# A change to a kernel

A Trainium2 kernel in raw Bass. Each change is traced through the code before it is run; then its result is given, and at the end why.

## The inputs

From the reference program:

~~~python
kernel_name = 'mk_decoder_preln_d1_seqx_r4_f136d1'
~~~

The reference program's inputs, by name, type and shape:

~~~text
x: float32 [4, 512, 256]
ctx_1024: float32 [4, 512, 256]
L0_attn_W_in: float32 [768, 256]
L0_attn_conv_w: float32 [384, 1, 4]
L0_attn_conv_b: float32 [384]
L0_attn_W_g: float32 [768, 384]
L0_attn_b_g: float32 [768]
L0_attn_forget_base: float32 [384]
L0_attn_W_out: float32 [256, 384]
L0_xattn_wq: float32 [256, 256]
L0_xattn_bq: float32 [256]
L0_xattn_wk: float32 [256, 256]
L0_xattn_bk: float32 [256]
L0_xattn_wv: float32 [256, 256]
L0_xattn_bv: float32 [256]
L0_xattn_wo: float32 [256, 256]
L0_xattn_bo: float32 [256]
L0_xattn_pos_bias: float32 [512, 512]
L0_xattn_gamma: float32 [256]
L0_xattn_beta: float32 [256]
L0_xattn_w1: float32 [256, 1024]
L0_xattn_b1: float32 [1024]
L0_xattn_w2: float32 [1024, 256]
L0_xattn_b2: float32 [256]
L0_ffn_wqkv: float32 [2, 256, 1536]
L0_ffn_q_scale: float32 [2, 64]
L0_ffn_k_scale: float32 [2, 64]
L0_ffn_wo: float32 [2, 512, 256]
L0_ffn_ln_g: float32 [2, 256]
L0_ffn_ln_b: float32 [2, 256]
L0_ffn_w1: float32 [2, 256, 1364]
L0_ffn_b1: float32 [2, 1364]
L0_ffn_w2: float32 [2, 682, 256]
L0_ffn_b2: float32 [2, 256]
~~~

## The kernel

This version passes the check below. Parts that the changes do not touch are left out, as marked.

~~~python
from contextlib import ExitStack
import concourse.bass as bass
from concourse import mybir
F32 = mybir.dt.float32
F32R = mybir.dt.float32r
ALU = mybir.AluOpType
ACT = mybir.ActivationFunctionType
AX_X = mybir.AxisListType.X
P = 128
NB, T, D = 4, 512, 256
TT = T // P
NT = NB * TT
KD = D // P
RH = 384
KR = RH // P
TAPS = 4
FH = 1024
KF = FH // P
LAYERS, HEADS, DH = 2, 8, 64
INNER = HEADS * DH
KI = INNER // P
HID = 682
KH = 6
HLAST = HID - (KH - 1) * P
WM_PIECES = 3
WM_PIECE = 356
WM_QUARTER = WM_PIECES * WM_PIECE
WIN_COLS, WG_COLS = KD * 2 * RH, KR * 2 * RH
W1_COLS, W2_COLS = KD * 2 * HID, KH * D
WM_COLS = NB * WM_QUARTER
BAND = 64
QK_SCALE = 8.0
LN_EPS = 1e-5
BETA_EPS = 1e-6
NEG = -1e30
C_CONVW, C_CONVB, C_BG, C_FB = 0, 12, 15, 21
C_BQ, C_BK, C_BV, C_B1 = 24, 26, 28, 30
NCOL = 38
L_G, L_B, L_B1A, L_B1G = 0, 2, 4, 10
NLCOL = 16
R_BO, R_GAMMA, R_BETA, R_B2 = range(4)
TQC, TQS, TKC, TKS = range(4)
def build(nc, stages, x, ctx_in, cols_in, rows_in, w_in, w_gate, w_out, wq, wk, wv, wo_x, pos_bias,
          w1_x, w2_x, lcols_in, qk_scale, rope, wqkv, wo_l, wm_l, out):
    with ExitStack() as ctx:
        def sb(name, shape, dt=F32, stack=ctx):
            return stack.enter_context(nc.sbuf_tensor(name, shape, dt))
        def signals(names):
            return [ctx.enter_context(nc.semaphore(n)) for n in names.split()]
        bank = [ctx.enter_context(nc.psum_tensor(f"bank{i}", [P, 512], F32)) for i in range(8)]
        stream = sb("stream", [P, NT, D])
        cols = sb("cols", [P, NCOL])
        ident = sb("ident", [P, P])
        minus_half = sb("minus_half", [P, 2 * HEADS])
        mask = sb("mask", [P, 2 * P])
        stats = sb("stats", [P, TT, 12])
        mean_var = sb("mean_var", [P, TT, 2])
        var_eps = sb("var_eps", [P, TT])
        rstd = sb("rstd", [P, TT])
        normed = sb("normed", [P, TT, D])
        t_hi = sb("t_hi", [P, KD, T], F32R)
        t_lo = sb("t_lo", [P, KD, T], F32R)
        lcols = sb("lcols", [P, LAYERS, NLCOL])
        inner = sb("inner", [P, NT, D])
        w_stage = sb("w_stage", [P, KD * 3 * INNER])
        st_scan = ExitStack()
        scanned = sb("scanned", [P, KR, T], stack=st_scan)
        st_scan.close()
        wo_sb = sb("wo_sb", [P, KI, D])
        qk_scale_sb = sb("qk_scale_sb", [P, LAYERS, 2, DH])
        rope_sb = sb("rope_sb", [P, 4, TT, DH])
        st12 = ExitStack()
        w_qkv_hi = sb("w_qkv_hi", [P, 3, KD, D], F32R, stack=st12)
        w_qkv_lo = sb("w_qkv_lo", [P, 3, KD, D], F32R, stack=st12)
        w_o = sb("w_o", [P, KD, D], stack=st12)
        st_in = ExitStack()
        w_in_hi = sb("w_in_hi", [P, KD, 2 * RH], F32R, stack=st_in)
        w_in_lo = sb("w_in_lo", [P, KD, 2 * RH], F32R, stack=st_in)
        w_gate_hi = sb("w_gate_hi", [P, KR, 2 * RH], F32R, stack=st_in)
        w_gate_lo = sb("w_gate_lo", [P, KR, 2 * RH], F32R, stack=st_in)
        st_in.close()
        emb = sb("emb", [P, NT, D], stack=st12)
        ew_t = sb("ew_t", [P, TT, T], stack=st12)
        ek = sb("ek", [P, KD, T], stack=st12)
        ekv = sb("ekv", [P, KD, T], stack=st12)
        eq = sb("eq", [P, KD, T], stack=st12)
        ew_stat = sb("ew_stat", [P, TT, 2], stack=st12)
        minus_bq = sb("minus_bq", [P, KD], stack=st12)
        kstat = sb("kstat", [P, KD, 3], stack=st12)
        st_bias = ExitStack()
        ew = sb("ew", [P, TT, T], stack=st_bias)
        st_bias.close()
        w_1_lo = sb("w_1_lo", [P, KD, FH], F32R, stack=st12)
        w_1_hi = sb("w_1_hi", [P, KD, FH], F32R, stack=st12)
        w_2 = sb("w_2", [P, KF, D], stack=st12)
        rows = sb("rows", [P, 4, D], stack=st12)
        st1 = ExitStack()
        w_out_sb = sb("w_out_sb", [P, KR, D], stack=st1)
        raw = sb("raw", [P, KR, TAPS - 1 + T], stack=st1)
        conv = sb("conv", [P, KR, T], stack=st1)
        conv_hi = sb("conv_hi", [P, KR, T], F32R, stack=st1)
        conv_lo = sb("conv_lo", [P, KR, T], F32R, stack=st1)
        gate_act = sb("gate_act", [P, 2, KR, T], stack=st1)
        th_in = sb("th_in", [P, KR, T], stack=st1)
        alpha = sb("alpha", [P, KR, T], stack=st1)
        beta = sb("beta", [P, KR, T], stack=st1)
        fb_tmp = sb("fb_tmp", [P, 3, KR], stack=st1)
        m4sp = sb("m4sp", [P, KR], stack=st1)
        half_bf = sb("half_bf", [P, 2 * KR], stack=st1)
        quarter = sb("quarter", [P, 1], stack=st1)
        st1.close()
        st2 = ExitStack()
        ek_tok = sb("ek_tok", [P, TT, D], stack=st2)
        ekv_tok = sb("ekv_tok", [P, TT, D], stack=st2)
        y = sb("y", [P, KD, T], stack=st2)
        mix = sb("mix", [P, TT, D], stack=st2)
        a_tok = sb("a_tok", [P, TT, D], stack=st2)
        a_hi = sb("a_hi", [P, KD, T], F32R, stack=st2)
        a_lo = sb("a_lo", [P, KD, T], F32R, stack=st2)
        a_b2 = sb("a_b2", [P, TT, D], stack=st2)
        ff = sb("ff", [P, KF, T], stack=st2)
        mixed_out = sb("mixed_out", [P, TT, D], stack=st2)
        lstats = sb("lstats", [P, 2, TT, 6], stack=st2)
        lmv = sb("lmv", [P, 2, TT, 2], stack=st2)
        lveps = sb("lveps", [P, 2, TT], stack=st2)
        lrstd = sb("lrstd", [P, 2, TT], stack=st2)
        st2.close()
        st12.close()
        wqkv_hi = sb("wqkv_hi", [P, KD, 3 * INNER], F32R)
        wqkv_lo = sb("wqkv_lo", [P, KD, 3 * INNER], F32R)
        x_hi = sb("x_hi", [P, KD * (T + 1)], F32R)
        x_lo = sb("x_lo", [P, KD * (T + 1)], F32R)
        x_tile = sb("x_tile", [P, 2, D])
        rope_l = sb("rope_l", [P, 4, TT, DH])
        squares = sb("squares", [P, 2, INNER])
        rot = sb("rot", [P, 4, INNER])
        wm_hi = sb("wm_hi", [P, WM_COLS], F32R)
        wm_lo = sb("wm_lo", [P, WM_COLS], F32R)
        q_tok = sb("q_tok", [P, 2, INNER])
        k_tok = sb("k_tok", [P, 2, INNER])
        norms = sb("norms", [P, 3, 2 * HEADS])
        q_rnorm = sb("q_rnorm", [P, 4, HEADS])
        row_max = sb("row_max", [P, 2, HEADS])
        row_bias = sb("row_bias", [P, 2, HEADS])
        row_sum = sb("row_sum", [P, 2, HEADS])
        row_rsum = sb("row_rsum", [P, HEADS])
        v_tok = sb("v_tok", [P, TT, INNER])
        last_hi = sb("last_hi", [P, T], F32R)
        last_lo = sb("last_lo", [P, T], F32R)
        shifted = sb("shifted", [P, TT, P])
        q_heads = sb("q_heads", [P, HEADS, P])
        h_t = sb("h_t", [P, KD, T])
        st_att = ExitStack()
        k_t = sb("k_t", [P, KI, T], stack=st_att)
        scores = sb("scores", [P, 2, 2, 2 * P], stack=st_att)
        probs = sb("probs", [P, 2, 2, 2 * P], stack=st_att)
        probs_t = sb("probs_t", [P, 2, 4, P], stack=st_att)
        o_tok = sb("o_tok", [P, INNER], stack=st_att)
        o_t = sb("o_t", [P, KI, P], stack=st_att)
        st_att.close()
        hidden = sb("hidden", [P, 2, T])
        hidden_hi = sb("hidden_hi", [P, KH - 1, T], F32R)
        hidden_lo = sb("hidden_lo", [P, KH - 1, T], F32R)
        (x0_in, xr_in, col_in, w1s_in, wg_in, wor_in, aft_in, ctx_sem, pos_in, mlp_in, rows_sem) = signals(
            "x0_in xr_in col_in w1s_in wg_in wor_in aft_in ctx_sem pos_in mlp_in rows_sem")
        (pool_ready, fb_step, fb_vec, ready_consts) = signals("pool_ready fb_step fb_vec ready_consts")
        (n_stats, n_aggr, n_eps, n_rstd, n_norm) = signals("n_stats n_aggr n_eps n_rstd n_norm")
        (a_tp, a_tp_out, a_full, a_thf, a_th, a_gelu, a_exp, a_sq, a_beta, a_raw, a_tap0, a_tap, a_conv,
         a_xs0, a_xs, a_scan, a_gh, a_o, a_res) = signals(
            "a_tp a_tp_out a_full a_thf a_th a_gelu a_exp a_sq a_beta a_raw a_tap0 a_tap a_conv "
            "a_xs0 a_xs a_scan a_gh a_o a_res")
        (e_band, e_max, e_neg, e_exp, e_tp, e_tp_out) = signals("e_band e_max e_neg e_exp e_tp e_tp_out")
        (b_emb, b_embo, b_tp, b_tp_out, b_full, b_kmax, b_kbias, b_ek, b_ekv, b_eq, b_tk, b_tk_out, b_aft, b_den,
         b_rec, b_y, b_o, b_mix, b_ta, b_ta_out, b_relu, b_f1, b_ab2, b_f2, b_sum, b_res) = signals(
            "b_emb b_embo b_tp b_tp_out b_full b_kmax b_kbias b_ek b_ekv b_eq b_tk b_tk_out b_aft b_den b_rec "
            "b_y b_o b_mix b_ta b_ta_out b_relu b_f1 b_ab2 b_f2 b_sum b_res")
        (l_stats, l_aggr, l_eps, l_rstd, l_mid, a_out, l_out) = signals(
            "l_stats l_aggr l_eps l_rstd l_mid a_out l_out")
        (n_inner, b_x2, out_sum) = signals("n_inner b_x2 out_sum")
        (c_zero, c_tab, c_lcols, c_xs, c_xt, c_xt_out, c_p, c_sq, c_v, c_ss, c_clip, c_rn, c_rq, c_rope, c_add,
         c_kn, c_t, c_kt, c_qe, c_qo, c_qk, c_tt, c_nb, c_ex, c_pt, c_pt_out, c_pv, c_ri, c_on, c_ot, c_ot_out,
         c_wo, c_res) = signals(
            "c_zero c_tab c_lcols c_xs c_xt c_xt_out c_p c_sq c_v c_ss c_clip c_rn c_rq c_rope c_add c_kn c_t "
            "c_kt c_qe c_qo c_qk c_tt c_nb c_ex c_pt c_pt_out c_pv c_ri c_on c_ot c_ot_out c_wo c_res")
        (d_shift, d_stats, d_aggr, d_eps, d_rstd, d_norm, d_tp, d_tp_out, d_w1, d_gelu, d_act, d_w2, d_res0) = signals(
            "d_shift d_stats d_aggr d_eps d_rstd d_norm d_tp d_tp_out d_w1 d_gelu d_act d_w2 d_res0")
        (rope_in, wqkv_in, wo_in, wm_in, wq_hi, wq_lo, wm_copied, wm_split, c_xt_lo, d_full, d_in_hi, d_in_lo,
         d_hi) = signals(
            "rope_in wqkv_in wo_in wm_in wq_hi wq_lo wm_copied wm_split c_xt_lo d_full d_in_hi d_in_lo d_hi")
        (out_sem,) = signals("out_sem")
        (win_hi, win_lo, wg_hi, wg_split, wx_in, wx_hi, wx_lo, ctx_last, a_tp_lo, a_conv_hi, a_conv_lo, b_tp_lo,
         b_ta_lo) = signals(
            "win_hi win_lo wg_hi wg_split wx_in wx_hi wx_lo ctx_last a_tp_lo a_conv_hi a_conv_lo b_tp_lo b_ta_lo")
        w_raw = inner[:, :, :].rearrange("p n d -> p (n d)")
        C_ZERO = 6
        tiles = lambda b: bass.ts(b, TT) if not isinstance(b, int) else slice(b * TT, (b + 1) * TT)
        block = ctx.enter_context(nc.Block())
        xv = x.rearrange("b (t p) d -> p (b t) d", p=P)
        ov = out.rearrange("b (t p) d -> p (b t) d", p=P)
        cv = ctx_in.rearrange("b (t p) d -> p (b t) d", p=P)
        def wait_alone(engine, sem, value):
            engine.wait_ge(sem, value)
            if not isinstance(value, int):
                engine.nop(nofuse=True)
        @block.sync
        def _(sp):
            sp.dma_start(stream[:, 0:TT, :], xv[:, 0:TT, :]).then_inc(x0_in, 16)
            sp.dma_start(cols[:, :], cols_in).then_inc(col_in, 16)
            sp.dma_start(w_raw[:, 0:WIN_COLS], w_in.rearrange("p k n -> p (k n)")).then_inc(w1s_in, 16)
            sp.dma_start(w_raw[:, WIN_COLS:WIN_COLS + WG_COLS], w_gate.rearrange("p k n -> p (k n)"))\
                .then_inc(wg_in, 16)
            sp.dma_start(stream[:, TT:NT, :], xv[:, TT:NT, :]).then_inc(xr_in, 16)
            sp.dma_start(w_out_sb[:, :, :], w_out).then_inc(wor_in, 16)
            sp.dma_start(ew[:, :, :], pos_bias).then_inc(pos_in, 16)
            sp.dma_start(rows[:, :, :], rows_in).then_inc(rows_sem, 16)
            sp.dma_start(w_o[:, :, :], wo_x).then_inc(aft_in, 16)
            sp.dma_start(w_2[:, :, :], w2_x).then_inc(mlp_in, 16)
            sp.dma_start(lcols[:, :, :], lcols_in).then_inc(rope_in, 16)
            sp.wait_ge(win_lo, 2 * KD)
            sp.wait_ge(wg_split, KR)
            for i, src in enumerate((wq, wk, wv)):
                sp.dma_start(w_raw[:, i * KD * D:(i + 1) * KD * D], src.rearrange("p k n -> p (k n)"))\
                    .then_inc(wx_in, 16)
            sp.dma_start(w_raw[:, 3 * KD * D:3 * KD * D + KD * FH], w1_x.rearrange("p k n -> p (k n)"))\
                .then_inc(wx_in, 16)
            sp.wait_ge(a_full, 12 * (NB - 1) + 2 * KR)
            sp.dma_start(emb[:, 0:NT - TT, :], cv[:, 0:NT - TT, :]).then_inc(ctx_sem, 16)
            sp.wait_ge(a_full, 12 * NB)
            sp.dma_start(emb[:, NT - TT:NT, :], cv[:, NT - TT:NT, :]).then_inc(ctx_last, 16)
            def load_att(l):
                sp.dma_start(w_stage[:, :], wqkv[l].rearrange("p k n -> p (k n)")).then_inc(wqkv_in, 16)
                if l:
                    sp.wait_ge(c_wo, l * NT)
                sp.dma_start(wo_sb[:, :, :], wo_l[l]).then_inc(wo_in, 16)
            def load_mlp(l, b):
                sp.dma_start(w_stage[:, 0:WM_QUARTER], wm_l[l, :, b * WM_QUARTER:(b + 1) * WM_QUARTER])\
                    .then_inc(wm_in, 16)
            def shift(l, b):
                m = l * NB + b
                sp.wait_ge(c_res, l * NT + b * TT + TT)
                sp.wait_ge(d_norm, 8 * m)
                sp.dma_start(shifted[1:P, :, :], inner[0:P - 1, b * TT:(b + 1) * TT, P:D]).then_inc(d_shift, 16)
                sp.dma_start(shifted[0:1, 1:TT, :], inner[P - 1:P, b * TT:(b + 1) * TT - 1, P:D]).then_inc(d_shift, 16)
            sp.wait_ge(a_o, 2 * NB)
            sp.dma_start(rope_sb[:, :, :, :], rope).then_inc(rope_in, 16)
            sp.dma_start(qk_scale_sb[:, :, :, :], qk_scale).then_inc(rope_in, 16)
            load_att(0)
            for l in range(LAYERS):
                sp.wait_ge(wq_lo, 2 * 3 * (l + 1))
                for b in range(NB):
                    if b:
                        sp.wait_ge(wm_split, WM_PIECES * (l * NB + b))
                    load_mlp(l, b)
                shift(l, 0)
                if l < LAYERS - 1:
                    sp.wait_ge(wm_split, WM_PIECES * NB * (l + 1))
                    load_att(l + 1)
                for b in range(1, NB):
                    shift(l, b)
            for b in range(NB):
                sp.wait_ge(out_sum, b + 1)
                sp.dma_start(ov[:, b * TT:(b + 1) * TT, :], stream[:, b * TT:(b + 1) * TT, :]).then_inc(out_sem, 16)
            sp.wait_ge(out_sem, 16 * NB)
        @block.gpsimd
        def _(pool):
            pool.memset(ident[:, :], 0.0).then_inc(pool_ready, 1)
            pool.memset(minus_half[:, :], -0.5).then_inc(pool_ready, 1)
            pool.memset(raw[:, :, 0:TAPS - 1], 0.0).then_inc(pool_ready, 1)
            pool.memset(mask[:, :], 0.0).then_inc(pool_ready, 1)
            pool.memset(quarter[:, :], 0.25 * (1.0 + BETA_EPS)).then_inc(pool_ready, 1)
            pool.wait_ge(pool_ready, 5)
            pool.affine_select(out=ident[:, :], in_=ident[:, :], compare_op=ALU.not_equal, fill=1.0, base=0,
                               pattern=[[-1, P]], channel_multiplier=1).then_inc(ready_consts, 1)
            pool.affine_select(out=mask[:, :], in_=mask[:, :], compare_op=ALU.is_ge, fill=NEG, base=P,
                               pattern=[[-1, 2 * P]], channel_multiplier=1).then_inc(pool_ready, 1)
            pool.wait_ge(pool_ready, 6)
            pool.affine_select(out=mask[:, :], in_=mask[:, :], compare_op=ALU.is_ge, fill=NEG, base=0,
                               pattern=[[1, 2 * P]], channel_multiplier=-1).then_inc(ready_consts, 1)
            def rstd_of(n):
                wait_alone(pool, n_aggr, 4 * n + 4)
                pool.tensor_scalar(var_eps[:, :], mean_var[:, :, 1], 1.0, LN_EPS, ALU.mult, ALU.add)\
                    .then_inc(n_eps, 1)
                pool.wait_ge(n_eps, n + 1)
                pool.tensor_tensor(rstd[:, :], var_eps[:, :], minus_half[:, 0:TT], ALU.pow).then_inc(n_rstd, 1)
            def round_conv(b):
                for j in range(KR):
                    wait_alone(pool, a_conv, 3 * b + j + 1)
                    pool.tensor_scalar(conv_hi[:, j, :], conv[:, j, :], 1.0, 0.0, ALU.mult, ALU.add).then_inc(a_conv_hi, 1)
            rstd_of(0)
            pool.wait_ge(wg_in, 16)
            for k in range(KR):
                raw_k = w_raw[:, WIN_COLS + k * 2 * RH:WIN_COLS + (k + 1) * 2 * RH]
                pool.tensor_scalar(w_gate_hi[:, k, :], raw_k, 1.0, 0.0, ALU.mult, ALU.add).then_inc(wg_hi, 1)
                pool.wait_ge(wg_hi, k + 1)
                pool.tensor_tensor(w_gate_lo[:, k, :], raw_k, w_gate_hi[:, k, :].bitcast(F32), ALU.subtract)\
# ... lines 296 to 308 left out
            def keep_emb(b):
                pool.wait_ge(b_emb, b + 1)
                pool.tensor_tensor(emb[:, tiles(b), :], normed[:, :, :],
                                   rows[:, R_BO:R_BO + 1, :].to_broadcast([P, TT, D]), ALU.add)\
                    .then_inc(b_embo, 1)
            def rstd_affine(i, s):
                wait_alone(pool, l_aggr, 4 * i + 4)
                pool.tensor_scalar(lveps[:, s, :], lmv[:, s, :, 1], 1.0, LN_EPS, ALU.mult, ALU.add)\
                    .then_inc(l_eps, 1)
                pool.wait_ge(l_eps, i + 1)
                pool.tensor_tensor(lrstd[:, s, :], lveps[:, s, :], minus_half[:, 0:TT], ALU.pow).then_inc(l_rstd, 1)
            def add_b2(b):
                pool.wait_ge(a_out, TT * b + TT)
                if not (isinstance(b, int) and b == 0):
                    pool.wait_ge(l_out, TT * b)
                pool.tensor_tensor(a_b2[:, :, :], a_tok[:, :, :],
                                   rows[:, R_B2:R_B2 + 1, :].to_broadcast([P, TT, D]), ALU.add).then_inc(b_ab2, 1)
            def add_out(b):
                pool.wait_ge(l_out, TT * b + TT)
                pool.tensor_tensor(stream[:, tiles(b), :], stream[:, tiles(b), :], mixed_out[:, :, :], ALU.add)\
                    .then_inc(b_x2, 1)
            pool.wait_ge(wx_in, 64)
            pieces = [(w_qkv_hi[:, i, :, :], w_qkv_lo[:, i, :, :]) for i in range(3)]
            pieces += [(w_1_hi[:, k:k + 1, h * (FH // 2):(h + 1) * (FH // 2)],
                        w_1_lo[:, k:k + 1, h * (FH // 2):(h + 1) * (FH // 2)]) for k in range(KD) for h in range(2)]
            def raw_piece(i, like):
                return w_raw[:, i * T:(i + 1) * T].rearrange("p (k n) -> p k n", k=like.shape[1])
            for i, (hi, lo) in enumerate(pieces):
                pool.tensor_scalar(hi, raw_piece(i, hi), 1.0, 0.0, ALU.mult, ALU.add).then_inc(wx_hi, 1)
            for i, (hi, lo) in enumerate(pieces[:3]):
                pool.wait_ge(wx_hi, i + 1)
                pool.tensor_tensor(lo, raw_piece(i, hi), hi.bitcast(F32), ALU.subtract).then_inc(wx_lo, 1)
            pool.wait_ge(rows_sem, 16)
            rstd_of(NB)
            keep_emb(0)
            rstd_of(NB + 1)
            keep_emb(1)
            pool.wait_ge(e_tp, TT)
            pool.wait_ge(wx_hi, len(pieces))
            for i, (hi, lo) in enumerate(pieces[3:]):
                pool.tensor_tensor(lo, raw_piece(3 + i, hi), hi.bitcast(F32), ALU.subtract).then_inc(wx_lo, 1)
            rstd_affine(0, 0)
            add_b2(0)
            def finish(b, nxt, norm2):
                if norm2:
                    rstd_of(2 * b + NB + 2)
                    keep_emb(b + 2)
                rstd_affine(2 * b + 1, 1)
                if nxt:
                    rstd_affine(2 * b + 2, 0)
                add_out(b)
                if nxt:
                    add_b2(b + 1)
                rstd_of(2 * b + NB + 3 if norm2 else b + 2 * NB)
            with pool.Fori(0, NB - 2) as b:
                finish(b, True, True)
            finish(NB - 2, True, False)
            def copy_tile(n, tile, par, batch_done):
                pool.wait_ge(b_res, batch_done)
                if not (isinstance(n, int) and n < 2):
                    wait_alone(pool, c_xt, n - 1)
                pool.tensor_copy(x_tile[:, par, :], inner[:, tile, :]).then_inc(c_xs, 1)
            def rotate(n, par):
                for i, dst in enumerate((q_tok, k_tok)):
                    pool.wait_ge(c_rope, 6 * n + 3 * i + 3)
                    if not (isinstance(n, int) and n < 2):
                        pool.wait_ge(c_t, 2 * n - 2)
                    pool.tensor_tensor(dst[:, par, :], rot[:, 2 * i, :], rot[:, 2 * i + 1, :], ALU.add)\
                        .then_inc(c_add, 1)
            def rnorm(n, w):
                pool.wait_ge(c_ss, n + 1)
                if not (isinstance(n, int) and n == 0):
                    wait_alone(pool, c_kn, n)
                pool.tensor_scalar(norms[:, 1, :], norms[:, 0, :], 1e-24, 1.0, ALU.max, ALU.mult).then_inc(c_clip, 1)
                pool.wait_ge(c_clip, n + 1)
                pool.tensor_tensor(norms[:, 2, :], norms[:, 1, :], minus_half[:, :], ALU.pow).then_inc(c_rn, 1)
                wait_alone(pool, c_rn, n + 1)
                pool.tensor_scalar(q_rnorm[:, w, :], norms[:, 2, 0:HEADS], QK_SCALE, 0.0, ALU.mult, ALU.add)\
                    .then_inc(c_rq, 1)
            def split_mlp_weights(l, b, piece):
                m = l * NB + b
                src = w_stage[:, piece * WM_PIECE:(piece + 1) * WM_PIECE]
                dst = bass.ds(b * WM_QUARTER + piece * WM_PIECE, WM_PIECE)
                wait_alone(pool, wm_in, 16 * m + 16)
                pool.tensor_copy(wm_hi[:, dst], src).then_inc(wm_copied, 1)
                pool.wait_ge(wm_copied, WM_PIECES * m + piece + 1)
                pool.tensor_tensor(wm_lo[:, dst], src, wm_hi[:, dst].bitcast(F32), ALU.subtract)\
                    .then_inc(wm_split, 1)
            def attention(n0, b, l, nxt):
                for w in range(TT):
                    if w == 0 or nxt:
                        copy_tile(n0 + w + 3, (b + (w + 3) // TT) * TT + (w + 3) % TT, (w + 3) % 2,
                                  l * NB + b + (w + 3) // TT + 1)
                    if w < 2 or nxt:
                        rotate(n0 + w + 2, w % 2)
                        rnorm(n0 + w + 2, (w + 2) % TT)
                    if w:
                        split_mlp_weights(l, b, w - 1)
            def mlp_rstd(m):
                wait_alone(pool, d_aggr, 4 * m + 4)
                pool.tensor_scalar(var_eps[:, :], mean_var[:, :, 1], 1.0, LN_EPS, ALU.mult, ALU.add)\
                    .then_inc(d_eps, 1)
                pool.wait_ge(d_eps, m + 1)
                pool.tensor_tensor(rstd[:, :], var_eps[:, :], minus_half[:, 0:TT], ALU.pow).then_inc(d_rstd, 1)
            pool.wait_ge(b_ta, KD * NB)
            pool.memset(x_hi[:, T:T + 1].bitcast(F32), 0.0).then_inc(c_zero, 1)
            pool.memset(x_lo[:, T:T + 1].bitcast(F32), 0.0).then_inc(c_zero, 1)
            copy_tile(0, 0, 0, 1)
            copy_tile(1, 1, 1, 1)
            rotate(0, 0)
            rnorm(0, 0)
            rstd_affine(2 * NB - 1, 1)
            copy_tile(2, 2, 0, 1)
            rotate(1, 1)
            rnorm(1, 1)
            add_out(NB - 1)
            pool.memset(q_heads[:, :, :], 0.0).then_inc(c_zero, 1)
            pool.wait_ge(c_zero, 3)
            pool.memset(last_hi[32:64, :].bitcast(F32), 1.0).then_inc(c_zero, 1)
            pool.wait_ge(c_zero, 4)
            pool.memset(last_lo[32:64, :].bitcast(F32), 0.0).then_inc(c_zero, 1)
            pool.wait_ge(c_zero, 5)
            pool.memset(shifted[0:1, 0, :], 0.0).then_inc(c_zero, 1)
            pool.wait_ge(c_zero, 6)
            rstd_of(3 * NB - 1)
            for l in range(LAYERS):
                n0 = l * NT
                with pool.Fori(0, NB - 1) as b:
                    attention(n0 + b * TT, b, l, True)
                attention(n0 + (NB - 1) * TT, NB - 1, l, False)
                mlp_rstd(l * NB)
                with pool.Fori(0, NB - 1) as b:
                    mlp_rstd(l * NB + b + 1)
                if l < LAYERS - 1:
                    for w in range(3):
                        copy_tile(n0 + NT + w, w, w % 2, (l + 1) * NB + 1)
                    for w in range(2):
                        rotate(n0 + NT + w, w)
                        rnorm(n0 + NT + w, w)
            for b in range(NB):
                pool.wait_ge(b_res, NB * LAYERS + b + 1)
                pool.tensor_tensor(stream[:, tiles(b), :], stream[:, tiles(b), :], inner[:, tiles(b), :], ALU.add)\
                    .then_inc(out_sum, 1)
        @block.vector
        def _(dve):
            def norm(n, b, to_inner=False):
                for t in range(TT):
                    dve.bn_stats(stats[:, t, 0:6], stream[:, b * TT + t, :]).then_inc(n_stats, 1)
                for t in range(TT):
                    wait_alone(dve, n_stats, 4 * n + t + 1)
                    dve.bn_aggr(mean_var[:, t, :], stats[:, t, 0:6]).then_inc(n_aggr, 1)
                dve.wait_ge(n_rstd, n + 1)
                for t in range(TT):
                    dst = inner[:, b * TT + t, :] if to_inner else normed[:, t, :]
                    done = n_norm if not to_inner else n_inner if t < TT - 1 else b_res
                    dve.tensor_scalar(dst, stream[:, b * TT + t, :], mean_var[:, t, 0:1],
                                      rstd[:, t:t + 1], ALU.subtract, ALU.mult).then_inc(done, 1)
            def conv_low(b, j):
                dve.wait_ge(a_conv_hi, 3 * b + j + 1)
                dve.tensor_tensor(conv_lo[:, j, :], conv[:, j, :], conv_hi[:, j, :].bitcast(F32), ALU.subtract)\
                    .then_inc(a_conv_lo, 1)
            def conv_taps(b):
                for j in range(KR):
                    dve.wait_ge(a_tap0, 3 * b + j + 1)
                    for k in range(1, TAPS):
                        ins = dve.scalar_tensor_tensor(
                            conv[:, j, :], raw[:, j, TAPS - 1 - k:TAPS - 1 - k + T],
                            cols[:, C_CONVW + TAPS * j + TAPS - 1 - k:C_CONVW + TAPS * j + TAPS - k],
                            conv[:, j, :], ALU.mult, ALU.add)
                        if k < TAPS - 1:
                            ins.then_inc(a_tap, 1)
                            dve.wait_ge(a_tap, 6 * b + 2 * j + k)
                        else:
                            ins.then_inc(a_conv, 1)
                    if j:
                        conv_low(b, j - 1)
                conv_low(b, KR - 1)
            def low_part(b, out, done):
                for c in range(KD):
                    dve.wait_ge(out, KD * b + c + 1)
                    dve.tensor_tensor(t_lo[:, c, :], bank[c][:, :], t_hi[:, c, :].bitcast(F32), ALU.subtract)\
                        .then_inc(done, 1)
            def gated_input(b, j):
                dve.wait_ge(a_th, 3 * b + j + 1)
                dve.scalar_tensor_tensor(th_in[:, j, :], th_in[:, j, :], 1.0, conv[:, j, :], ALU.add,
                                         ALU.mult).then_inc(a_xs0, 1)
            def recurrence(b):
                dve.wait_ge(a_beta, b + 1)
                for j in range(KR):
                    dve.wait_ge(a_xs0, 3 * b + j + 1)
                    dve.tensor_tensor(th_in[:, j, :], th_in[:, j, :], beta[:, j, :], ALU.mult).then_inc(a_xs, 1)
                if not (isinstance(b, int) and b == 0):
                    dve.wait_ge(a_o, 2 * b)
                for j in range(KR):
                    dve.wait_ge(a_xs, 3 * b + j + 1)
                    dve.tensor_tensor_scan(scanned[:, j, :], alpha[:, j, :], th_in[:, j, :], 0.0, ALU.mult,
                                           ALU.add).then_inc(a_scan, 1)
                dve.wait_ge(a_gelu, 3 * b + 3)
                for j in range(KR):
                    dve.wait_ge(a_scan, 3 * b + j + 1)
                    dve.tensor_tensor(scanned[:, j, :], scanned[:, j, :], gate_act[:, b % 2, j, :], ALU.mult)\
                        .then_inc(a_gh, 1)
            def residual(b):
                for h in range(2):
                    dve.wait_ge(a_o, 2 * b + h + 1)
                    t = slice(0, 2)
                    s = stream[:, bass.ds(b * TT + 2 * h, 2), :]
                    dve.tensor_tensor(s, s, bank[6 + h][:, :].rearrange("p (t d) -> p t d", t=2), ALU.add)\
                        .then_inc(a_res, 1)
            def embed(b, n):
                dve.wait_ge(a_res, 2 * b + 2)
                if isinstance(b, int) and b == 0:
                    dve.wait_ge(a_tp, 2 * NB)
                else:
                    dve.wait_ge(b_tp, 2 * b)
                    dve.wait_ge(b_embo, b)
                norm(n, b)
                dve.wait_ge(n_norm, 4 * (NB + b) + 4)
                dve.tensor_tensor(normed[:, :, :], normed[:, :, :], emb[:, tiles(b), :], ALU.add).then_inc(b_emb, 1)
            def keys_values(b):
                for m in range(KD):
                    dve.wait_ge(b_full, 6 * b + m + 1)
                    dve.tensor_reduce(kstat[:, m, 0:1], bank[2 + m][:, :], AX_X, ALU.max).then_inc(b_kmax, 1)
                for m in range(KD):
                    bk = cols[:, C_BK + m:C_BK + m + 1]
# ... lines 534 to 556 left out
            def lstat(i, s, src, done, of):
                for t in range(TT):
                    dve.wait_ge(done, of + t // 2 + 1)
                    dve.bn_stats(lstats[:, s, t, :], src[:, t, :]).then_inc(l_stats, 1)
                for t in range(TT):
                    wait_alone(dve, l_stats, 4 * i + t + 1)
                    dve.bn_aggr(lmv[:, s, t, :], lstats[:, s, t, :]).then_inc(l_aggr, 1)
# ... lines 564 to 573 left out
            def mixed(b):
                dve.wait_ge(b_embo, b + 1)
                for h in range(2):
                    dve.wait_ge(b_o, 2 * b + h + 1)
                    dve.tensor_tensor(mix[:, 2 * h:2 * h + 2, :], emb[:, bass.ds(b * TT + 2 * h, 2), :],
                                      bank[6 + h][:, :].rearrange("p (t d) -> p t d", t=2), ALU.add)\
                        .then_inc(b_mix, 1)
                lstat(2 * b, 0, mix, b_mix, 2 * b)
            def to_a(b):
                dve.wait_ge(b_ab2, b)
                dve.wait_ge(b_ta, 2 * b)
                if isinstance(b, int) and b == 0:
                    norm_affine(0, 0, mix, a_tok, 0, a_out)
                else:
                    norm_affine(2 * b, 0, mix, a_tok, 2 * b - 1, a_out)
            def add_mlp(b, h):
                dve.wait_ge(b_f2, 2 * b + h + 1)
                dve.tensor_tensor(a_b2[:, 2 * h:2 * h + 2, :], a_b2[:, 2 * h:2 * h + 2, :],
                                  bank[6 + h][:, :].rearrange("p (t d) -> p t d", t=2), ALU.add)\
                    .then_inc(b_sum, 1)
            def mlp_sum(b):
                dve.wait_ge(b_ab2, b + 1)
                for h in range(2):
                    add_mlp(b, h)
                lstat(2 * b + 1, 1, a_b2, b_sum, 2 * b)
# ... lines 599 to 657 left out
            def a_low(b):
                for c in range(KD):
                    dve.wait_ge(b_ta_out, KD * b + c + 1)
                    dve.tensor_tensor(a_lo[:, c, :], bank[c][:, :], a_hi[:, c, :].bitcast(F32), ALU.subtract)\
                        .then_inc(b_ta_lo, 1)
# ... lines 663 to 666 left out
            def mixing(b, norm2):
# ... lines 668 to 676 left out
                a_low(b + 1)
                dve.wait_ge(b_x2, b)
                norm_affine(2 * b + 1, 1, a_b2, mixed_out, 2 * b + 2, l_out)
                dve.wait_ge(b_x2, b + 1)
                norm(2 * b + NB + 3 if norm2 else b + 2 * NB, b, to_inner=True)
                if norm2:
# ... lines 683 to 698 left out
            def rope_products(n, w, i):
                src = bank[i][:, :].rearrange("p (h d) -> p h d", d=DH)
                dve.wait_ge(c_sq, 2 * n + i + 1)
                if not (isinstance(n, int) and n == 0):
                    dve.wait_ge(c_add, 2 * n - 1 + i)
                cos = rope_l[:, 2 * i, w:w + 1, :].to_broadcast([P, HEADS, DH])
                dve.tensor_tensor(rot[:, 2 * i, :].rearrange("p (h d) -> p h d", d=DH), src, cos, ALU.mult)\
                    .then_inc(c_rope, 1)
                rotated = rot[:, 2 * i + 1, :].rearrange("p (h d) -> p h d", d=DH)
                for lo, other in ((0, DH // 2), (DH // 2, 0)):
                    sin = rope_l[:, 2 * i + 1, w:w + 1, lo:lo + DH // 2].to_broadcast([P, HEADS, DH // 2])
                    dve.tensor_tensor(rotated[:, :, lo:lo + DH // 2], src[:, :, other:other + DH // 2], sin,
                                      ALU.mult).then_inc(c_rope, 1)
            def sum_squares(n):
                dve.wait_ge(c_sq, 2 * n + 2)
                dve.wait_ge(c_clip, n)
                dve.tensor_reduce(norms[:, 0, :], squares[:, :, :].rearrange("p i (h d) -> p (i h) d", d=DH), AX_X,
                                  ALU.add).then_inc(c_ss, 1)
            def norm_keys(n, par):
                dve.wait_ge(c_add, 2 * n + 2)
                dve.wait_ge(c_rn, n + 1)
                k = k_tok[:, par, :].rearrange("p (h d) -> p h d", d=DH)
                dve.tensor_tensor(k, k, norms[:, 2, HEADS:2 * HEADS].unsqueeze(2).to_broadcast([P, HEADS, DH]),
                                  ALU.mult).then_inc(c_kn, 1)
            def q_odd(n):
                dve.wait_ge(c_t, 2 * n + 2)
                dve.tensor_copy(q_heads[64:128, :, :].rearrange("p (c e) t -> p e c t", e=2)[:, 1, :, :],
                                bank[2][64:128, :].rearrange("p (c t) -> p c t", t=P)).then_inc(c_qo, 1)
            def masked(n, w, i, first=False):
# ... lines 728 to 740 left out
            def normalise(n, w):
# ... lines 742 to 744 left out
                dve.wait_ge(c_pv, 4 * n + 4)
                dve.tensor_tensor(o_tok[:, :].rearrange("p (h d) -> p h d", d=DH),
                                  bank[3][:, :].rearrange("p (h d) -> p h d", d=DH),
                                  row_rsum[:, :].unsqueeze(2).to_broadcast([P, HEADS, DH]), ALU.mult)\
                    .then_inc(c_on, 1)
            def o_transposed(n):
                dve.wait_ge(c_ot, n + 1)
                dve.tensor_copy(o_t[:, :, :].rearrange("p c t -> p (c t)"), bank[2][:, :]).then_inc(c_ot_out, 1)
            def att_residual(n, tile):
                dve.wait_ge(c_wo, n + 1)
                dve.tensor_tensor(inner[:, tile, :], inner[:, tile, :], bank[2][:, 0:D], ALU.add).then_inc(c_res, 1)
# ... lines 756 to 797 left out
            def x_low(n, w, src):
                dve.wait_ge(c_xt_out, n + 1)
                columns = slice(w * P, (w + 1) * P)
                dve.tensor_tensor(x_lo[:, :].rearrange("p (c t) -> p c t", t=T + 1)[:, :, columns],
                                  src.rearrange("p (c t) -> p c t", t=P),
                                  x_hi[:, :].bitcast(F32).rearrange("p (c t) -> p c t", t=T + 1)[:, :, columns],
                                  ALU.subtract).then_inc(c_xt_lo, 1)
            def mlp_stats(m, b, t):
                dve.wait_ge(d_shift, 32 * m + 32)
                for i, src in enumerate((inner[:, b * TT + t, 0:P], shifted[:, t, :])):
                    dve.bn_stats(stats[:, t, 6 * i:6 * i + 6], src).then_inc(d_stats, 1)
            def mlp_aggr(m):
                for t in range(TT):
                    wait_alone(dve, d_stats, 8 * m + 2 * t + 2)
                    dve.bn_aggr(mean_var[:, t, :], stats[:, t, :]).then_inc(d_aggr, 1)
            def mlp_norm(m, b):
                dve.wait_ge(d_rstd, m + 1)
                dve.wait_ge(d_tp, 2 * m)
                for t in range(TT):
                    for i, src in enumerate((inner[:, b * TT + t, 0:P], shifted[:, t, :])):
                        dve.tensor_scalar(normed[:, t, i * P:(i + 1) * P], src, mean_var[:, t, 0:1],
                                          rstd[:, t:t + 1], ALU.subtract, ALU.mult).then_inc(d_norm, 1)
            def input_low(m):
                for c in range(KD):
                    dve.wait_ge(d_in_hi, 2 * m + c + 1)
                    dve.tensor_tensor(t_lo[:, c, :], h_t[:, c, :], t_hi[:, c, :].bitcast(F32), ALU.subtract)\
                        .then_inc(d_in_lo, 1)
            def split_qkv(l, i):
                for k in range(KD):
                    part = slice(i * INNER, (i + 1) * INNER)
                    dve.wait_ge(wq_hi, 6 * l + 2 * i + k + 1)
                    dve.tensor_tensor(wqkv_lo[:, k, part], w_stage[:, :].rearrange("p (k n) -> p k n", k=KD)[:, k, part],
                                      wqkv_hi[:, k, part].bitcast(F32), ALU.subtract).then_inc(wq_lo, 1)
# ... lines 831 to 858 left out
                def low(j):
                    r = P if j < KH - 1 else HLAST
                    hi, lo = (hidden_hi[:, j, :], hidden_lo[:, j, :]) if j < KH - 1 else (last_hi, last_lo)
                    dve.wait_ge(d_hi, KH * m + j + 1)
                    dve.tensor_tensor(lo[0:r, :], hidden[0:r, j % 2, :], hi[0:r, :].bitcast(F32), ALU.subtract)\
                        .then_inc(d_act, 1)
# ... lines 865 to 904 left out
            ahead(0, 6)
            dve.wait_ge(b_x2, NB - 1)
            norm_affine(2 * NB - 1, 1, a_b2, mixed_out, 2 * NB - 1, l_out)
            for l in range(LAYERS):
                n0 = l * NT
                ahead(l, 7)
                if l == 0:
                    dve.wait_ge(c_zero, C_ZERO)
                ahead(l, 8)
                masked(n0, 0, 0)
                masked(n0, 0, 1)
                if l == 0:
                    dve.wait_ge(b_x2, NB)
                    norm(3 * NB - 1, NB - 1, to_inner=True)
                with dve.Fori(0, NB - 1) as b:
# ... lines 920 to 925 left out
        def _(act):
            def transposed_out(b):
                for c in range(KD):
                    act.wait_ge(a_tp, 2 * b + c + 1)
                    act.activation(t_hi[:, c, :], bank[c][:, :], ACT.Copy).then_inc(a_tp_out, 1)
# ... lines 931 to 939 left out
            def gelu_gate(b):
                for j in range(KR):
                    act.wait_ge(a_full, 12 * b + KR + j + 1)
                    act.activation(gate_act[:, b % 2, j, :], bank[2 + (KR + j) % 4][:, :], ACT.Gelu).then_inc(a_gelu, 1)
# ... lines 944 to 975 left out
            def betas(b):
                for j in range(KR):
                    act.wait_ge(a_exp, 3 * b + j + 1)
                    act.activation(beta[:, j, :], alpha[:, j, :], ACT.Square).then_inc(a_sq, 1)
                act.wait_ge(a_sq, 3 * b + 3)
                act.activation(beta[:, :, :], beta[:, :, :], ACT.Sqrt, bias=quarter[:, 0:1], scale=-0.25)\
                    .then_inc(a_beta, 1)
# ... lines 983 to 993 left out
            def bias_transposed(j):
                act.wait_ge(e_tp, j + 1)
                act.activation(ew_t[:, j, :], bank[6 + j % 2][:, :], ACT.Copy).then_inc(e_tp_out, 1)
            def transposed_emb(b):
                for c in range(KD):
                    act.wait_ge(b_tp, 2 * b + c + 1)
                    act.activation(t_hi[:, c, :], bank[c][:, :], ACT.Copy).then_inc(b_tp_out, 1)
            def exps(b):
                for m in range(KD):
                    act.wait_ge(b_kbias, 2 * b + m + 1)
                    act.activation(ek[:, m, :], bank[2 + m][:, :], ACT.Exp, bias=kstat[:, m, 2:3]).then_inc(b_ek, 1)
                    if m:
                        exp_q(b, 0)
            def exp_q(b, m):
                act.wait_ge(b_full, 6 * b + 4 + m + 1)
                act.activation(eq[:, m, :], bank[2 + m][:, :], ACT.Exp, bias=minus_bq[:, m:m + 1], scale=-1.0)\
                    .then_inc(b_eq, 1)
            def by_token(b):
                for i, dst in enumerate((ek_tok, ek_tok, ekv_tok, ekv_tok)):
                    h = i % 2
                    act.wait_ge(b_tk, 4 * b + i + 1)
                    act.activation(dst[:, 2 * h:2 * h + 2, :],
                                   bank[2 + (2 + i) % 4][:, :].rearrange("p (t d) -> p t d", t=2), ACT.Copy)\
                        .then_inc(b_tk_out, 1)
            def a_transposed(b):
                for c in range(KD):
                    act.wait_ge(b_ta, 2 * b + c + 1)
                    act.activation(a_hi[:, c, :], bank[c][:, :], ACT.Copy).then_inc(b_ta_out, 1)
            def mlp_x(b):
                for c in range(KF):
                    act.wait_ge(b_f1, KF * b + c + 1)
                    act.activation(ff[:, c, :], bank[2 + (2 + c) % 4][:, :], ACT.Relu,
                                   bias=cols[:, C_B1 + c:C_B1 + c + 1]).then_inc(b_relu, 1)
# ... lines 1027 to 1035 left out
            def mixing(b, norm2):
                exps(b + 1)
                a_transposed(b)
                exp_q(b + 1, 1)
                mlp_x(b)
                by_token(b + 1)
                if norm2:
                    transposed_emb(b + 2)
# ... lines 1044 to 1048 left out
            def x_transposed(n, w, src):
                act.wait_ge(c_xt, n + 1)
                act.activation(x_hi[:, :].rearrange("p (c t) -> p c t", t=T + 1)[:, :, w * P:(w + 1) * P],
                               src.rearrange("p (c t) -> p c t", t=P), ACT.Copy)\
                    .then_inc(c_xt_out, 1)
            def square(n, i):
                act.wait_ge(c_p, 3 * n + i + 1)
                act.wait_ge(c_ss, n)
                act.activation(squares[:, i, :], bank[i][:, :], ACT.Square).then_inc(c_sq, 1)
            def values(n, w):
                act.wait_ge(c_p, 3 * n + 3)
                act.activation(v_tok[:, w, :], bank[0][:, :], ACT.Copy).then_inc(c_v, 1)
            def keys(n, w):
                act.wait_ge(c_t, 2 * n + 1)
                act.activation(k_t[:, :, w * P:(w + 1) * P], bank[2][:, :].rearrange("p (c t) -> p c t", t=P),
                               ACT.Copy).then_inc(c_kt, 1)
            def q_even(n):
                act.wait_ge(c_t, 2 * n + 2)
                act.activation(q_heads[0:64, :, :].rearrange("p (c e) t -> p e c t", e=2)[:, 0, :, :],
                               bank[2][0:64, :].rearrange("p (c t) -> p c t", t=P), ACT.Copy).then_inc(c_qe, 1)
            def exps(n, w, i):
# ... lines 1070 to 1119 left out
            def mlp_input(m, l):
                for c in range(KD):
                    act.wait_ge(d_tp, 2 * m + c + 1)
                    act.activation(h_t[:, c, :], bank[c][:, :], ACT.Identity, bias=lcols[:, l, L_B + c:L_B + c + 1],
                                   scale=lcols[:, l, L_G + c:L_G + c + 1]).then_inc(d_tp_out, 1)
                for c in range(KD):
                    act.wait_ge(d_tp_out, 2 * m + c + 1)
                    act.activation(t_hi[:, c, :], h_t[:, c, :], ACT.Copy).then_inc(d_in_hi, 1)
            def round_qkv(l, i):
                act.wait_ge(wqkv_in, 16 * l + 16)
                for k in range(KD):
                    part = slice(i * INNER, (i + 1) * INNER)
                    act.activation(wqkv_hi[:, k, part], w_stage[:, :].rearrange("p (k n) -> p k n", k=KD)[:, k, part],
                                   ACT.Copy).then_inc(wq_hi, 1)
# ... lines 1134 to 1169 left out
            for step in range(6):
                ahead(0, step)
            act.wait_ge(c_zero, C_ZERO)
            for l in range(LAYERS):
                n0 = l * NT
# ... lines 1175 to 1182 left out
        def _(pe):
            def product(out, terms):
                for i, (stationary, moving) in enumerate(terms):
                    ins = pe.matmul(out, stationary, moving, start=(i == 0), stop=(i == len(terms) - 1))
                return ins
            def transpose_in(b):
                pe.wait_ge(n_norm, 4 * b + 4)
                for c in range(KD):
                    for t in range(TT):
                        ins = pe.transpose(bank[c][:, t * P:(t + 1) * P], normed[:, t, c * P:(c + 1) * P],
                                           ident[:, :])
                    ins.then_inc(a_tp, 1)
# ... lines 1195 to 1263 left out
            def transpose_emb(b):
                pe.wait_ge(b_emb, b + 1)
                for c in range(KD):
                    for t in range(TT):
                        ins = pe.transpose(bank[c][:, t * P:(t + 1) * P], normed[:, t, c * P:(c + 1) * P],
                                           ident[:, :])
                    ins.then_inc(b_tp, 1)
# ... lines 1271 to 1287 left out
            def keys_by_token(b):
                for i in range(4):
# ... lines 1290 to 1293 left out
                    if not (isinstance(b, int) and b == 0):
                        pe.wait_ge(b_relu, KF * (b - 1) + 5 + i)
                    for t in range(2):
                        for m in range(KD):
# ... lines 1298 to 1320 left out
            def transpose_a(b):
                pe.wait_ge(a_out, TT * b + TT)
                for c in range(KD):
                    for t in range(TT):
                        ins = pe.transpose(bank[c][:, t * P:(t + 1) * P], a_tok[:, t, c * P:(c + 1) * P],
                                           ident[:, :])
                    ins.then_inc(b_ta, 1)
            def mlp_up_x(b, nxt):
                pe.wait_ge(b_ta_lo, 2 * b + 2)
                for c in range(KF):
                    if c >= 4:
                        pe.wait_ge(b_relu, KF * b + c - 3)
                    elif nxt:
                        pe.wait_ge(b_ekv if c < 2 else b_eq, 2 * (b + 1) + c % 2 + 1)
                    product(bank[2 + (2 + c) % 4][:, :], [
                        (w[:, k, c * P:(c + 1) * P], a[:, k, :]) for k in range(KD)
                        for w, a in ((w_1_hi, a_hi), (w_1_hi, a_lo), (w_1_lo, a_hi))]).then_inc(b_f1, 1)
            def mlp_down_x(b, t):
                if t == 0:
                    pe.wait_ge(b_mix, 2 * b + 2)
                for k in range(KF):
                    if t == 0:
                        pe.wait_ge(b_relu, KF * b + k + 1)
                    ins = pe.matmul(bank[6 + t // 2][:, (t % 2) * D:(t % 2 + 1) * D],
                                    ff[:, k, t * P:(t + 1) * P], w_2[:, k, :], start=(k == 0), stop=(k == KF - 1))
                if t % 2:
                    ins.then_inc(b_f2, 1)
# ... lines 1348 to 1375 left out
            def transpose_x(n, par, dst, free):
                for sem, v in free:
                    pe.wait_ge(sem, v)
                pe.wait_ge(c_xs, n + 1)
                for c in range(KD):
                    ins = pe.transpose(dst[:, c * P:(c + 1) * P], x_tile[:, par, c * P:(c + 1) * P], ident[:, :])
                ins.then_inc(c_xt, 1)
            def qkv(n, w, i):
# ... lines 1384 to 1390 left out
                product(bank[i % 2][:, :], [
                    (x[:, k * T + w * P:k * T + (w + 1) * P], m[:, k, i * INNER:(i + 1) * INNER])
                    for k in range(KD)
                    for x, m in ((x_hi, wqkv_hi), (x_hi, wqkv_lo), (x_lo, wqkv_hi))]).then_inc(c_p, 1)
            def transpose_k(n, par, free):
                for sem, v in free:
                    pe.wait_ge(sem, v)
                pe.wait_ge(c_kn, n + 1)
                for c in range(KI):
                    ins = pe.transpose(bank[2][:, c * P:(c + 1) * P], k_tok[:, par, c * P:(c + 1) * P], ident[:, :])
                ins.then_inc(c_t, 1)
            def transpose_q(n, par):
                pe.wait_ge(c_kt, n + 1)
                for c in range(KI):
                    ins = pe.transpose(bank[2][:, c * P:(c + 1) * P], q_tok[:, par, c * P:(c + 1) * P], ident[:, :])
                ins.then_inc(c_t, 1)
            def score(n, w, i):
# ... lines 1408 to 1414 left out
                for e in range(2):
                    nk = (w + 1) * P - k0
                    ins = pe.matmul(bank[6 + i % 2][:, e * 2 * P:e * 2 * P + nk], q_heads[:, 2 * i + e, :],
                                    k_t[:, i, k0:(w + 1) * P], start=True, stop=True)
                ins.then_inc(c_qk, 1)
# ... lines 1420 to 1443 left out
            def transpose_o(n, free):
                for sem, v in free:
                    pe.wait_ge(sem, v)
                pe.wait_ge(c_on, n + 1)
                for c in range(KI):
                    ins = pe.transpose(bank[2][:, c * P:(c + 1) * P], o_tok[:, c * P:(c + 1) * P], ident[:, :])
                ins.then_inc(c_ot, 1)
            def project_o(n):
                pe.wait_ge(c_ot_out, n + 1)
                for k in range(KI):
                    ins = pe.matmul(bank[2][:, 0:D], o_t[:, k, :], wo_sb[:, k, :], start=(k == 0), stop=(k == KI - 1))
                ins.then_inc(c_wo, 1)
            def attention(n0, l, nxt):
# ... lines 1457 to 1497 left out
            def transpose_mlp(m):
                pe.wait_ge(d_norm, 8 * m + 8)
                for c in range(KD):
                    for t in range(TT):
                        ins = pe.transpose(bank[c][:, t * P:(t + 1) * P], normed[:, t, c * P:(c + 1) * P],
                                           ident[:, :])
                    ins.then_inc(d_tp, 1)
# ... lines 1505 to 1587 left out
def _chunks(w):
    k, n = w.shape
    return w.reshape(k // P, P, n).transpose(1, 0, 2)
def _columns(v):
    return v.reshape(-1, P).T
def kernel(**inputs):
# ... lines 1594 to 1605 left out
    def hid_columns(v):
        full = np.zeros((KH * P,), f32)
        full[:HID] = v
        return _columns(full)
# ... lines 1610 to 1644 left out
    for name, v in named.items():
        v = np.ascontiguousarray(v)
        arrays[f"in_{name}_dram"] = v
        args.append(nc.dram_tensor(f"in_{name}_dram", v.shape, mybir.dt.from_np(v.dtype), kind="ExternalInput").ap())
    args.append(nc.dram_tensor("out_0_dram", (NB, T, D), F32, kind="ExternalOutput").ap())
# ... lines 1650 to 1652 left out
STAGES = 3
~~~

## The check

Each version is built for the chip and then run in the instruction-level simulator with its race detector on. The run must end, and the outputs must be finite and agree with the reference within bounds. A version can fail by a data race, a semaphore race, a deadlock, NaN or inf, wrong values, a read of memory that it has not written, or a refusal by the build. The simulator fills memory that was never written with NaN and refuses most reads of bytes that still belong to an earlier tile.

## Change 1, to the kernel above

~~~diff
--- before.py
+++ after.py
@@ -415,13 +415,7 @@
             pool.memset(x_lo[:, T:T + 1].bitcast(F32), 0.0).then_inc(c_zero, 1)
             copy_tile(0, 0, 0, 1)
             copy_tile(1, 1, 1, 1)
-            rotate(0, 0)
-            rnorm(0, 0)
-            rstd_affine(2 * NB - 1, 1)
-            copy_tile(2, 2, 0, 1)
-            rotate(1, 1)
-            rnorm(1, 1)
-            add_out(NB - 1)
+            pool.wait_ge(b_f1, KF * NB)
             pool.memset(q_heads[:, :, :], 0.0).then_inc(c_zero, 1)
             pool.wait_ge(c_zero, 3)
             pool.memset(last_hi[32:64, :].bitcast(F32), 1.0).then_inc(c_zero, 1)
@@ -430,6 +424,13 @@
             pool.wait_ge(c_zero, 5)
             pool.memset(shifted[0:1, 0, :], 0.0).then_inc(c_zero, 1)
             pool.wait_ge(c_zero, 6)
+            rotate(0, 0)
+            rnorm(0, 0)
+            rstd_affine(2 * NB - 1, 1)
+            copy_tile(2, 2, 0, 1)
+            rotate(1, 1)
+            rnorm(1, 1)
+            add_out(NB - 1)
             rstd_of(3 * NB - 1)
             for l in range(LAYERS):
                 n0 = l * NT
~~~

### Trace

1. The diff, hunk by hunk.
 - First hunk (Pool): the seven calls `rotate(0, 0)` to `add_out(NB - 1)` leave their place. `pool.wait_ge(b_f1, KF * NB)`, value 32, takes it. The memsets of `q_heads`, `last_hi[32:64]`, `last_lo[32:64]` and `shifted[0:1, 0, :]` now follow that wait, with `c_zero` going 3, 4, 5, 6.
 - Second hunk (Pool): the same seven calls return after `wait_ge(c_zero, 6)` and before `rstd_of(3 * NB - 1)`. No shape, bank or tag changes.

2. Waits that used to stand before the memsets: `c_rope` 3, 6, 9, 12; `c_ss` 1, 2; `l_aggr` 4 * 7 + 4 = 32; `b_res` 1; `c_xt` 1; and `l_out` 4 * 3 + 4 = 16 in `add_out(3)`. The only new one is `b_f1` 32, while `b_ta` 8 stays in front.

3. What bytes do the memsets hit? Everything from `w_qkv_hi` to `lrstd` sits in `st12` or nested stacks and is closed, so `wqkv_hi` starts again at the same base. Offsets in bytes per partition from that base, old side:
 - `w_qkv_hi` and `w_qkv_lo` end at 12288, `w_o` 14336, `emb` 30720, `ew_t` 38912, `ek` 43008, `ekv` 47104, `eq` 51200, the small ones 51264.
 - `w_1_lo` 59456, `w_1_hi` 67648, `w_2` 75840, `rows` 79936.
 - `st2`: `ek_tok` 84032, `ekv_tok` 88128, `y` 92224, `mix` 96320, `a_tok` 100416, `a_hi` 104512, `a_lo` 108608, `a_b2` 112704, `ff` 129088.

4. New side: `wqkv_hi`, `wqkv_lo` end at 24576, `x_hi` 28680, `x_lo` 32784, `x_tile` 34832, `rope_l` 38928, `squares` 43024, `rot` 51216, `wm_hi` 68304, `wm_lo` 85392, `q_tok` 89488, `k_tok` 93584, `norms` through `row_rsum` 94128, `v_tok` 102320, `last_hi` 104368, `last_lo` 106416, `shifted` 108464, `q_heads` 112560. Padding of a few tens of bytes per small tensor does not change the picture.

5. `last_hi` (102320 to 104368) lies in `a_hi`; `last_lo` and `shifted` lie in `a_hi` and `a_lo`. Are their readers done? The readers are the matmuls of `mlp_up_x`, 8 `b_f1` increments per b. The last product of b = 3 brings 32, and matmuls complete in program order. DVE's read of `a_hi` in `a_low(3)` precedes through `b_ta_lo` 8. These three memsets are covered by the new wait.

6. `q_heads` (108464 to 112560) covers the last 144 bytes of `a_lo` and almost all of `a_b2` (108608 to 112704). Who uses `a_b2` after `b_f1` reaches 32?
 - Pool `add_b2(3)` wrote it in `finish(2, True, False)`, raising `b_ab2` to 4.
 - DVE `add_mlp(3, h)` does `dve.wait_ge(b_f2, 2 * b + h + 1)`, 7 and 8, then reads and writes `a_b2`. `b_f2` comes from `mlp_down_x(3, t)`, which waits `b_relu` up to 32; that last relu waits `b_f1` 32. So both adds come after the moment that frees Pool's memset.
 - Then `lstat(7, 1, a_b2, ...)` and `norm_affine(7, 1, a_b2, mixed_out, ...)` read it.

7. Does anything order the memset against `add_mlp(3, 0)`? Pool waits only `b_ta` 8, `b_res` 1 and `b_f1` 32, all before `b_f2` 7. DVE waits `b_ab2` 4, which was raised before the memset, and `b_f2`, raised by PE. No printed DVE wait in `mlp_sum` names `c_zero` or another Pool increment after the memset; `wait_ge(c_zero, C_ZERO)` comes only after the last `norm_affine`. The two engines therefore touch the same bytes with no order. Before the change, `add_out(3)`'s wait on `l_out` 16 stood between them, and those increments follow the last reads of `a_b2`.

8. Consequence for values: if the memset lands first, the a + b2 term becomes zero in the last batch; if later, part of the sum or its statistics is lost. Either is finite but wrong, and follows from the race.

9. Could `b_f1` 32 hang? It needs `a_out` 16 and `b_ta_lo` 8. `rstd_affine(6, 0)` is in `finish(2, ...)`, before the wait, and `a_low(b + 1)` for b = 2 is in DVE's `mixing`. ACT and PE placement of the last `mlp_x` and `mlp_up_x` against `ahead` steps is left out, and no printed line makes them need `c_add` or `c_clip`. A cycle is not shown.

10. Does moving the seven calls break counts? `c_zero` still reaches 6, and `rotate`, `rnorm`, `rstd_affine` and `add_out` keep their relative order and waits. DVE's `c_zero` wait follows `ahead(l, 7)` and is only satisfied earlier.

11. Weighing: the memset of `q_heads` over live `a_b2` is unordered on every schedule, whereas a hang would depend on unseen placement. The wrong values are downstream of the race. The forecast is a data race between Pool's `q_heads` memset and DVE's `add_mlp` for the last batch.

Verdict before the run: it fails with a data race (chance of passing: 4 in 100).

### Result

The version read memory that it had not written, or went out of bounds.

~~~text
RuntimeError: Attempt to read data for sbuf tensor a_b2 (id: 65) accessed memory that's potentially conflicting with
  - q_heads (line 47, 
~~~

## Trying a fix

Steps 6 and 7 found it: the message's tensor `a_b2` (id: 65) is read after Pool's early `q_heads` memset claimed its bytes; the text stops after "line 47, ". A repair can put that memset behind `add_out(NB - 1)`, whose `l_out` wait follows the last reads.

~~~diff
--- before.py
+++ after.py
@@ -417,12 +417,11 @@
             copy_tile(1, 1, 1, 1)
             pool.wait_ge(b_f1, KF * NB)
-            pool.memset(q_heads[:, :, :], 0.0).then_inc(c_zero, 1)
+            pool.wait_ge(c_zero, 2)
+            pool.memset(last_hi[32:64, :].bitcast(F32), 1.0).then_inc(c_zero, 1)
             pool.wait_ge(c_zero, 3)
-            pool.memset(last_hi[32:64, :].bitcast(F32), 1.0).then_inc(c_zero, 1)
+            pool.memset(last_lo[32:64, :].bitcast(F32), 0.0).then_inc(c_zero, 1)
             pool.wait_ge(c_zero, 4)
-            pool.memset(last_lo[32:64, :].bitcast(F32), 0.0).then_inc(c_zero, 1)
+            pool.memset(shifted[0:1, 0, :], 0.0).then_inc(c_zero, 1)
             pool.wait_ge(c_zero, 5)
-            pool.memset(shifted[0:1, 0, :], 0.0).then_inc(c_zero, 1)
-            pool.wait_ge(c_zero, 6)
             rotate(0, 0)
             rnorm(0, 0)
@@ -432,4 +431,6 @@
             rnorm(1, 1)
             add_out(NB - 1)
+            pool.memset(q_heads[:, :, :], 0.0).then_inc(c_zero, 1)
+            pool.wait_ge(c_zero, 6)
             rstd_of(3 * NB - 1)
             for l in range(LAYERS):
~~~

The `q_heads` memset now follows `l_out` 16, hence every use of `a_b2`. The other three memsets stay early over `a_hi` and `a_lo`, whose last readers are covered by `b_f1` 32. `c_zero` still ends at 6, the value that the printed DVE and ACT waits name. The remaining risk is a left-out wait for an intermediate `c_zero` count, or a second overlap that the first error hid; both look unlikely. Chance of passing: 88 in 100.

The patched version failed with a data race.

~~~text
RaceCondition: Serialization hazard (Pool instruction with Q7 core 2 writing SBUF partitions 32-47 then Pool instruction with Q7 core 0 writing SBUF partitions 32-47): the earlier instruction is Pool instruction #98 and engine Pool is only synchronized with Pool instructions through #96 when the current instruction issues; two Q7 cores both reading, or both writing, the same 16 SBUF partitions at the same time can corrupt data and hang the Pool engine (seen on trn2 hardware). Make the Pool engine wait for the earlier instruction's completion before it issues the current one.
Earlier instruction:
I-385 :  PL TensorCopy wait:S[b_res]>=1 out=[dt.float32@x_tile_set+256:[[512, 128], [1, 256]]] in=[dt.float32@inner_set+256:[[4096, 128], [1, 256]]]  update:S[c_xs]++1
Current instruction:
[cut]
~~~

### A second try, on top of the first

The first fault is gone; the first patch opened this second one. Its move of `q_heads` took away a full-height memset whose completion, at `c_zero` 3, also covered the Pool copies before it. The new `pool.wait_ge(c_zero, 2)` reaches only `x_lo`, which is why Pool is synchronized through #96 and not #98. The earlier instruction, I-385, is `copy_tile(1, 1, 1, 1)`: `x_tile_set+256`, all 128 partitions, raising `c_xs` to 2. The current instruction is cut; it is the `last_hi[32:64, :]` memset, the next Pool write. Its cores count from partition 32, so core 0 writes 32-47, which core 2 writes in the copy. A repair must wait for that copy: `c_xs` 2. The later partition-32 memset and the `shifted` memset already have such waits.

~~~diff
--- before.py
+++ after.py
@@ -418,4 +418,5 @@
             pool.wait_ge(b_f1, KF * NB)
             pool.wait_ge(c_zero, 2)
+            pool.wait_ge(c_xs, 2)
             pool.memset(last_hi[32:64, :].bitcast(F32), 1.0).then_inc(c_zero, 1)
             pool.wait_ge(c_zero, 3)
~~~

The two startup copies raise `c_xs` to exactly 2, so the wait completes on Pool's own earlier work and cannot add a cycle; `copy_tile(2, 2, 0, 1)` raises it to 3 only afterwards. From there `c_zero` 3, 4 and 5 separate the shifted-start memsets, and everything after starts at partition 0. `q_heads` stays behind `add_out`. What remains is a fault in left-out lines that the earlier stops hid. Chance of passing: 91 in 100.

The patched version passed the check.

The run confirms that `q_heads` behind `add_out(NB - 1)` and the wait on `c_xs` 2 together pass the check; the patched version was not run on a chip. The patch cures both faults. That `l_out` 16 follows the last read of `a_b2` rests on the body of `norm_affine`, which is left out. The patch gives up the early place of the `q_heads` memset, while the memsets of `last_hi`, `last_lo` and `shifted` stay early. No run tested the `c_xs` wait without `c_zero` 2 beside it. No other place to mend shows in the printed lines.

## Why change 1 failed

The deciding rule comes from the check: most reads, under the old name, of bytes that a later tensor has taken are refused. Before the change, the wait on `l_out` in `add_out(NB - 1)` protected these bytes. A chip would be harmed too (not run): zeros would replace parts of the sum, or late sums would spoil the zeros of `q_heads`.

The second fault has its own rule: in Pool compute the cores count from an operand's start partition, so two Pool instructions with different start partitions can have two cores both reading, or both writing, the same 16 partitions at once, even in different bytes. The later instruction must then wait for the earlier one to complete.

The trace in hindsight. Steps 3 to 7 reached the cause; step 11 named the wrong kind of failure. Step 7 ended with "The two engines therefore touch the same bytes with no order", and step 11 turned that into a race report without asking which check fires first. The stated check "refuses most reads of bytes that still belong to an earlier tile". The printed order points to the answer: `b_f1` 32 frees the memset, while `add_mlp` still needs the last relus and `mlp_down_x` before `b_f2` 7. The memset is therefore likely to come first.

The values in step 8 are what a chip could give; in the run the read is refused before any value is compared. Step 2 left out the wait on `c_kn` 1 in `rnorm(1, 1)`, which DVE's `norm_keys` raises, and Pool's own waits on `c_clip`, `c_rn` and `l_eps` in the moved block; this changes nothing in the verdict.

The second fault was not in the change: there `pool.wait_ge(c_zero, 3)` after the `q_heads` memset also covered the copies before it. The first try brought it in, and its forecast weighed `c_zero` counts for other engines without asking what that wait did for Pool itself. The patched version waits for the copies directly.

To carry over. When a first write to a tensor that reuses closed-stack bytes moves earlier, add up the offsets and check its new wait against the last read and the last write of every old tensor beneath. If the write is likely to land before such a read, this checker may refuse the read, as here, rather than report a race. When a Pool instruction is moved away from a wait, check which earlier Pool instructions that wait also covered, above all before an operand that starts at another partition.
